# A change to a kernel

A Trainium2 kernel in Tile. Each change is traced through the code before it is run; then its result is given, and at the end why.

## The inputs

From the reference program:

~~~python
kernel_name = 'mk_conv_preact_d2_conv_nchw64_e1c7c7'
def setup_inputs(seed: int = 0):
    np.random.seed(seed)
    _w = jnp.asarray
    def _rec_inputs():
        import jax
        import jax.numpy as jnp
        _gk = jax.random.key(seed)
        x = -0.0006537 + 1.001 * jax.random.normal(jax.random.fold_in(_gk, 1), (4, 64, 96, 96), jnp.float32)
        return x
    x = _rec_inputs()
    def _L0_conv_setup():
        import jax, jax.numpy as jnp
        import numpy as np
        key = jax.random.key(seed)
        ks = jax.random.split(key, 10)
        B, C, H, W = (4, 64, 96, 96)
        C8 = C // 8
        R = C // 16
        s = 0.05
        return {'x': jax.random.normal(ks[0], (B, C, H, W), dtype=jnp.float32), 'wq': jax.random.normal(ks[1], (C8, C), dtype=jnp.float32) * s, 'bq': jnp.zeros((C8,), dtype=jnp.float32), 'wk': jax.random.normal(ks[2], (C8, C), dtype=jnp.float32) * s, 'bk': jnp.zeros((C8,), dtype=jnp.float32), 'wv': jax.random.normal(ks[3], (C, C), dtype=jnp.float32) * s, 'bv': jnp.zeros((C,), dtype=jnp.float32), 'ca_w1': jax.random.normal(ks[4], (R, C), dtype=jnp.float32) * s, 'ca_w2': jax.random.normal(ks[5], (C, R), dtype=jnp.float32) * s}
    _L0_conv_all = _L0_conv_setup()
    _L0_conv_in = {k: v for k, v in _L0_conv_all.items() if k in ('wq', 'bq', 'wk', 'bk', 'wv', 'bv', 'ca_w1', 'ca_w2', )}
    del _L0_conv_all
    def _L1_conv_setup():
        import jax, jax.numpy as jnp
        import numpy as np
        key = jax.random.key(seed)
        ks = jax.random.split(key, 5)
        B, C_in, C_out, H, W, k = (16, 64, 64, 256, 256, 16)
        scale = 1.0 / (C_in * C_out)
        return {'u': jax.random.normal(ks[0], (B, C_in, H, W), dtype=jnp.float32), 'W_pos_re': scale * jax.random.normal(ks[1], (C_in, C_out, k, k), dtype=jnp.float32), 'W_pos_im': scale * jax.random.normal(ks[2], (C_in, C_out, k, k), dtype=jnp.float32), 'W_neg_re': scale * jax.random.normal(ks[3], (C_in, C_out, k, k), dtype=jnp.float32), 'W_neg_im': scale * jax.random.normal(ks[4], (C_in, C_out, k, k), dtype=jnp.float32)}
    _L1_conv_all = _L1_conv_setup()
    _L1_conv_in = {k: v for k, v in _L1_conv_all.items() if k in ('W_pos_re', 'W_pos_im', 'W_neg_re', 'W_neg_im', )}
    del _L1_conv_all
    return {
        "x": x,
        "L0_conv_wq": _L0_conv_in["wq"],
        "L0_conv_bq": _L0_conv_in["bq"],
        "L0_conv_wk": _L0_conv_in["wk"],
        "L0_conv_bk": _L0_conv_in["bk"],
        "L0_conv_wv": _L0_conv_in["wv"],
        "L0_conv_bv": _L0_conv_in["bv"],
        "L0_conv_ca_w1": _L0_conv_in["ca_w1"],
        "L0_conv_ca_w2": _L0_conv_in["ca_w2"],
        "L1_conv_W_pos_re": _L1_conv_in["W_pos_re"],
        "L1_conv_W_pos_im": _L1_conv_in["W_pos_im"],
        "L1_conv_W_neg_re": _L1_conv_in["W_neg_re"],
        "L1_conv_W_neg_im": _L1_conv_in["W_neg_im"],
    }
~~~

## The kernel

This version passes the check below. Parts that the changes do not touch are left out, as marked.

~~~python
from contextlib import ExitStack
import concourse.bass as bass
import concourse.tile as tile
from concourse import mybir
from concourse._compat import with_exitstack
F32 = mybir.dt.float32
F32R = mybir.dt.float32r
AF = mybir.ActivationFunctionType
ALU = mybir.AluOpType
AX = mybir.AxisListType
PSUM = bass.MemoryType.PSUM
P = 128
B, C, H, W = 4, 64, 96, 96
N = H * W
NPAIR = B // 2
C8 = C // 8
R = C // 16
KW = 16
KH = 32
NB = 512
NBLK = N // NB
NCH = N // P
TILES = 2 * NCH
SIZE, HEAD = 7, 3
DIRECT = 7
AHEAD = 6 * SIZE
ALL = NPAIR * NBLK * TILES
ENGINES = {mybir.EngineType.PE, mybir.EngineType.Activation, mybir.EngineType.DVE}
LAG = 8
SIDE = 4
U = KH * KW * 4
UPAD = 4 * SIDE
STRIP = 8 * W
SQ = 32
NSQ = H // SQ
NSTRIP = N // STRIP
ADDED = (6, 8, 10)
GN_EPS = 1e-5
QK = 4 * C8
FIRST = {"wq": P, "wk": P, "wv": P + QK, "pav": P, "bq": 1, "bk": 1, "low": 2, "nhalf": 1,
         "bv": P, "bqk": QK}
SECOND = {"w1": 2 * R, "w2": P, "ident": P, "fw": 2 * KW, "fh": 4 * KH, "gh": 2 * H, "gw": 4 * W}
PLACE, _at = {}, 0
for _name, _n in {**FIRST, **SECOND}.items():
    PLACE[_name] = slice(_at, _at + _n)
    _at += _n
NCONST = _at
NFIRST = sum(FIRST.values())
NSLOT = 6
NLATE = 3 * NSQ * P
@with_exitstack
def tile_kernel(ctx: ExitStack, tc: tile.TileContext, x, cst, late, spec, out):
# ... lines 53 to 55 left out
    const = ctx.enter_context(tc.tile_pool(name="const", bufs=1))
    xpool = ctx.enter_context(tc.tile_pool(name="xpool", bufs=1))
    small = ctx.enter_context(tc.tile_pool(name="small", bufs=2))
    dram = ctx.enter_context(tc.tile_pool(name="dram", bufs=1, space=bass.MemoryType.DRAM))
    cs = const.tile([P, NCONST], F32, tag="cs", name="cs")
    xs = []
    for p in range(NPAIR):
        xt = xpool.tile([P, N], F32, tag=f"x{p}", name=f"x{p}")
        for s in range(9):
            cols = bass.ts(s, N // 9)
            queue = nc.scalar if p == 0 and s % 2 else nc.sync
            queue.dma_start(xt[:, cols], xf[bass.ts(p, P), cols])
        if p == 0:
# ... lines 69 to 71 left out
    vT = xpool.tile([P, NCH, P], F32, tag="vT", name="vT")
    def named(name, rows=P):
        return cs[:rows, PLACE[name]]
    pav, nhalf, low_sb, ident = named("pav"), named("nhalf"), named("low"), named("ident")
    turn = [0]
    def evacuate(dst, src):
        turn[0] ^= 1
        if turn[0]:
            nc.vector.tensor_copy(dst, src)
        else:
            nc.scalar.copy(dst, src)
    def group_stats(stats, bank, name):
        mv = small.tile([P, 2], F32, tag=f"mv_{name}", name=f"mv_{name}", bufs=1)
        mr = small.tile([P, 2], F32, tag=f"mr_{name}", name=f"mr_{name}")
        t = small.tile([P, 1], F32, tag="t", name=f"t_{name}")
        def first():
            nc.vector.bn_aggr(mv, stats.rearrange("p s k -> p (s k)"))
        def second():
            pm = bank(f"pm_{name}")
            nc.tensor.matmul(pm[:, 0:1], pav, mv[:, 0:1], start=True, stop=True)
            nc.vector.tensor_copy(mr[:, 0:1], pm[:, 0:1])
            d = small.tile([P, 1], F32, tag="d", name=f"d_{name}")
            nc.vector.tensor_tensor(d, mv[:, 0:1], mr[:, 0:1], ALU.subtract)
            nc.vector.scalar_tensor_tensor(t, d, d, mv[:, 1:2], ALU.mult, ALU.add)
        def third():
            pv = bank(f"pv_{name}")
            last = nc.tensor.matmul(pv[:, 0:1], pav, t, start=True, stop=True)
            ve = small.tile([P, 1], F32, tag="ve", name=f"ve_{name}")
            nc.vector.tensor_scalar(ve, pv[:, 0:1], GN_EPS, None, ALU.add)
            nc.gpsimd.tensor_tensor(mr[:, 1:2], ve, nhalf, ALU.pow)
            return last
        return mr, [first, second, third], mv
    def normalize(dst, src, mr):
        nc.vector.tensor_scalar(dst, src, mr[:, 0:1], mr[:, 1:2], ALU.subtract, ALU.mult)
    class Layer1:
        def __init__(self, p, gate, bank, move, queues):
            self.p, self.gate, self.bank, self.move, self.queues = p, gate, bank, move, queues
            self.vd = dram.tile([KH, 32, KW * C], F32, tag=f"vd{p}", name=f"vd_{p}")
            self.vt = None
        def combine(self, s, old):
            cols = bass.ts(s, STRIP)
            nc.vector.scalar_tensor_tensor(xs[self.p][:, cols], xs[self.p][:, cols], self.gate,
                                           old, ALU.mult, ALU.add)
        def spread(self, mr):
            p = self.p
            self.rs = small.tile([P, 3, 2], F32, tag="rs", name=f"rs_{p}")
# ... lines 118 to 124 left out
            m = small.tile([P, 2], F32, tag="m", name=f"m_{p}")
# ... lines 126 to 129 left out
        def constant_mode(self):
            for part in range(2):
                rows = bass.ts(part, C)
                at = self.ut[rows, 2 * part:2 * part + 2]
                nc.vector.tensor_tensor(at, at, self.rs[rows, 2, :], ALU.add)
# ... lines 135 to 176 left out
    class Hidden(Layer1):
        def __init__(self, p, gate, bank, move, work):
            super().__init__(p, gate, bank, move, (nc.sync,) * 3)
            self.work = work
            self.stats = small.tile([P, 2 * NSTRIP, 6], F32, tag="stats1", name=f"stats1_{p}")
            self.olds, self.xts, self.ah = {}, {}, None
            self.xd = dram.tile([NSTRIP, P, STRIP], F32, tag=f"xd{p}", name=f"xd_{p}")
            self.ad = dram.tile([H, 2 * KW, P], F32, tag=f"ad{p}", name=f"ad_{p}")
            self.zd = dram.tile([H, 2 * KW, 2, C], F32, tag=f"zd{p}", name=f"zd_{p}")
        def more_room(self):
            room = self.work.tile([P, 2 * KW * P], F32, tag="ah", name=f"room_{self.p}")
            rooms = [room[:, bass.ts(i, KW * C)] for i in range(4)]
            self.wts = (self.wts + rooms[:3]) * (KH // 8)
            self.place_of_vt = lambda: rooms[3]
        def fetch(self, s):
            p = self.p
            self.olds[s] = self.work.tile([P, STRIP], F32, tag="old", bufs=2, name=f"old_{p}_{s}")
            nc.sync.dma_start(self.olds[s], xf[bass.ts(p, P), bass.ts(s, STRIP)])
        def result(self, s, x1d):
            cols, old = bass.ts(s, STRIP), self.olds[s]
            if s + 1 < NSTRIP:
                self.fetch(s + 1)
            self.combine(s, old)
            nc.sync.dma_start(x1d[:, cols], xs[self.p][:, cols])
            nc.vector.transpose(old, xs[self.p][:, cols])
            nc.sync.dma_start(self.xd[s], old)
            for i in (2 * s, 2 * s + 1):
                nc.vector.bn_stats(self.stats[:, i, :], xs[self.p][:, bass.ts(i, STRIP // 2)])
        def turned(self, s):
            self.xts[s] = self.work.tile([W, STRIP // W * P], F32, tag="xT", bufs=2,
                                         name=f"xT_{self.p}_{s}")
            for n in range(NSQ):
                nc.sync.dma_start(
                    self.xts[s][bass.ts(n, SQ), :].rearrange("w (h k c) -> w h k c", k=4, c=SQ),
                    self.xd[s].rearrange("(k w) (h n c) -> n w h k c", k=4, n=NSQ, c=SQ)[n])
        def stats_steps(self):
            mr, steps, _ = group_stats(self.stats, self.bank, f"l1_{self.p}")
            return steps + [lambda: self.spread(mr)]
        def along_w(self, m):
# ... lines 216 to 220 left out
            ae = self.work.tile([P, NB], F32, tag="ae", bufs=2, name=f"ae_{self.p}_{m}")
            self.move(ae, pa)
            if self.ah is None:
                self.ah = self.work.tile([P, 2 * KW * P], F32, tag="ah", name=f"ah_{self.p}")
# ... lines 225 to 231 left out
        def along_h(self, b):
# ... lines 233 to 245 left out
            t = self.work.tile([P, NB], F32, tag="ae", bufs=2, name=f"t_{self.p}_{b}")
# ... lines 247 to 254 left out
        def weights(self, rows):
            for h in rows:
                nc.sync.dma_start(self.wts[h], spec[h])
        def back_h(self, e, half, b):
            first = e * KW + half * (KW // 2)
            ks, rows = slice(first, first + KW // 2), bass.ts(b, 2 * KH)
            pz = self.bank(f"pz_{self.p}_{b}_{e}_{half}")
            nc.tensor.matmul(pz[:H, :], named("gh")[rows, bass.ts(e, H)],
                             self.vt[rows, bass.ts(half, KW // 2 * C)], start=True, stop=True)
            zt = self.work.tile([P, NB], F32, tag="ae", bufs=2, name=f"zt_{self.p}_{b}_{first}")
            self.move(zt[:H, :], pz[:H, :])
            nc.sync.dma_start(self.zd[:, ks, b, :],
                                     zt[:H, :].rearrange("h (k o) -> h k o", o=C))
            if b == 1:
                for j in range(4):
                    nc.sync.dma_start(
                        self.z[32 * j + first:32 * j + first + KW // 2, :, :],
                        self.zd[j::4, ks, :, :].rearrange("h k b o -> k h (b o)"))
        def back_w(self, i, x1d):
            s = i // 2
            cols = bass.ts(s, STRIP)
            if i % 2 == 0:
                self.old = self.work.tile([P, STRIP], F32, tag="old", bufs=2,
                                          name=f"x1_{self.p}_{s}")
                nc.sync.dma_start(self.old, x1d[:, cols])
            py = self.bank(f"py_{self.p}_{i}")
            for b in range(2):
                nc.tensor.matmul(py[bass.ts(b, C), :4 * W], self.z[:, i, bass.ts(b, C)],
                                 named("gw"), start=True, stop=True)
            o = self.old[:, bass.ts(i % 2, 4 * W)]
            nc.vector.tensor_tensor(o, py[:, :4 * W], o, ALU.add)
            if i % 2:
                nc.sync.dma_start(outf[bass.ts(self.p, P), cols], self.old)
    with tc.tile_pool(name="work", bufs=1) as work, \
            tc.tile_pool(name="kv", bufs=1) as kvp, \
            tc.tile_pool(name="q", bufs=2) as qp, \
            tc.tile_pool(name="att", bufs=1) as attp, \
            tc.tile_pool(name="ps_s", bufs=1, space=PSUM) as ps_s:
        banks = ps_s.tile([P, 8, NB], F32, tag="banks", name="banks")
        spare = [0]
        at = attp.tile([P, 14, NB], F32, tag="at", name="at")
        kT = kvp.tile([P, NBLK, NB // 2], F32R, tag="kT", name="kT")
        split = [dram.tile([NBLK, QK, 3, NB], F32, tag=f"qk{p}", name=f"qk_{p}") for p in range(NPAIR)]
        def bank_a(name):
            return banks[:, spare[0], :]
        def halves(src, bias, name):
            shape = [P, src.shape[-1]]
            u = qp.tile(shape, F32, tag="turned", name=f"full_{name}")
            h = qp.tile(shape, F32R, tag="t", name=f"high_{name}", bufs=1)
            nc.vector.tensor_scalar(u, src, bias, None, ALU.add)
            nc.vector.tensor_copy(h, u)
            return u, h
        projected = [None]
        attended = [None]
        mark = [None]
        def low_or_high(dst, u, h, is_low):
            mark[0] = nc.vector.scalar_tensor_tensor(dst, h.bitcast(F32), is_low, u,
                                                     ALU.mult, ALU.add)
        def later(step):
            with tc.issue_after(mark[0].ins):
                step()
        def keys(p, s):
            pp = bank_a(f"pk_{p}_{s}")
            for e in range(2):
                cols = bass.ts(e, P // 2)
                projected[0] = nc.tensor.matmul(
                    pp[cols, :NB // 2], named("wk")[:, cols],
                    xs[p][:, bass.ts(2 * s + e, NB // 2)], start=True, stop=True)
            ku, kh = halves(pp[:, :NB // 2], named("bk"), f"k_{p}_{s}")
            low_or_high(kT[:, s, :], ku, kh, low_sb[:, 1:2])
        def values_of(p, s, width=P + QK):
            pp = banks[:, spare[0]:spare[0] + 2, :2 * width].rearrange(
                "p h (a m) -> p h a m", a=2)
            src = xs[p][:, bass.ts(s, NB)].rearrange("p (a m h) -> p a h m", a=2, h=2)
            for h in range(2):
                for a in range(2):
                    for e in range(2):
                        projected[0] = nc.tensor.matmul(
                            pp[bass.ts(e, P // 2), h, a, :], src[:, a, h, bass.ts(e, P // 2)],
                            named("wv")[:, :width], start=True, stop=True)
            def values():
                nc.vector.tensor_tensor(
                    vT[:, 4 * s:4 * s + 4, :].rearrange("p (h a) m -> p h a m", h=2),
                    pp[:, :, :, :P],
                    named("bv").unsqueeze(1).unsqueeze(1).to_broadcast([P, 2, 2, P]), ALU.add)
            if width == P:
                return values()
            u = qp.tile([P, 2, 2, QK], F32, tag="u", name=f"u_{p}_{s}", bufs=1)
            t = qp.tile([P, 3, 2, 2, QK], F32R, tag="t", name=f"t_{p}_{s}", bufs=1)
            nc.vector.tensor_tensor(
                u, pp[:, :, :, P:].rearrange("p h a m -> p a h m"),
                named("bqk").unsqueeze(1).unsqueeze(1).to_broadcast([P, 2, 2, QK]), ALU.add)
            values()
            of = u.rearrange("p a h (b t o) -> p t b (a h) o", b=2, t=2)
            pieces = [(of[:, 1, b].unsqueeze(3).to_broadcast([P, 4, C8, 2]),
                       t[:, b].rearrange("p a h (l o y) -> p l (a h) o y", l=2, y=2))
                      for b in range(2)]
            pieces += [(of[:, 0].rearrange("p b k o -> p k b o"),
                        t[:, 2].rearrange("p a h (b o l) -> p l (a h) b o", b=2, l=2))]
            for whole, to in pieces:
                nc.vector.tensor_copy(to[:, 0], whole)
                nc.vector.tensor_tensor(to[:, 1], whole, to[:, 0].bitcast(F32), ALU.subtract)
            turned = qp.tile([P, 3, 2, NB // 8], F32, tag="turned", name=f"turned_{p}_{s}")
            nc.vector.transpose(turned.rearrange("p k a (m h) -> p (k a) h m", h=2),
                                t.rearrange("p k a h m -> p (k a) h m").bitcast(F32))
            for g in range(4):
                nc.sync.dma_start(
                    split[p][s].rearrange("r k (a g m) -> g r (k a) m", a=2, g=4)[g],
                    turned[bass.ts(g, QK)].rearrange("r k a m -> r (k a) m"))
        def known_keys(p, s):
            for r in range(4):
                nc.sync.dma_start(
                    kT[bass.ts(r, QK), s, :].bitcast(F32),
                    split[p][s][:, r % 2, bass.ts(r // 2, NB // 2)])
        def queries(p, n):
            q = qp.tile([P, NB], F32R, tag="q", name=f"q_{p}_{n}")
            for i in range(8):
                nc.sync.dma_start(
                    q[bass.ts(i, QK // 2), :].bitcast(F32),
                    split[p][n][bass.ts(i // 2 % 2, QK // 2), 2, :])
            return q
        def first_queries():
            pq = bank_a("pq_first")
            projected[0] = nc.tensor.matmul(pq, named("wq"), xs[0][:, :NB], start=True, stop=True)
            qu, qh = at[:, 12, :], at[:, 13, :].bitcast(F32R)
            nc.vector.tensor_scalar(qu, pq, named("bq"), None, ALU.add)
            nc.vector.tensor_copy(qh, qu)
            q = qp.tile([P, NB], F32R, tag="q", name="q_first")
            low_or_high(q, qu, qh, low_sb[:, 0:1])
            return q
        def energies(t):
            for i in range(total[t] - sizes[t], total[t]):
                r = 32 * (i % 4)
                nc.tensor.matmul(banks[:, bank_of(i), :],
                                 kT[r:r + 32, i % TILES // 8, :].rearrange(
                                     "r (m h) -> r h m", h=2)[:, i // 4 % 2],
                                 ask[i // TILES][r:r + 32, :], start=True, stop=True)
        def bank_of(i):
            return order[burst[i]][i - total[burst[i]] + sizes[burst[i]]]
        def parts(t):
            head = heads[t]
            for lo, part in ((0, order[t][:head]), (head, order[t][head:])):
                if part:
                    yield 7 * (t % 2) + lo, min(part), len(part)
        def place(i):
            of, bank, _ = next(p for p in parts(burst[i]) if p[1] <= bank_of(i) < p[1] + p[2])
            return of + bank_of(i) - bank
        def sigmoids(t):
            for of, bank, n in parts(t):
                nc.scalar.activation(at[:, of:of + n, :], banks[:, bank:bank + n, :], AF.Sigmoid)
        def values_times(t):
            h = done[t - 1] if t else 0
            while h < done[t]:
                n = 1 if h % 2 or h + 1 == done[t] else 2
                yield h // 2, slice(h % 2 * NB // 2, (h % 2 + n) * NB // 2)
                h += n
        def attend(items):
            for pair, cols in items:
                n, j = divmod(pair, NCH)
                acc = banks[:, 7 - n % 2 * 7, :]
                for b in range(2):
                    half = slice(b * C, (b + 1) * C)
                    attended[0] = nc.tensor.matmul(
                        acc[half, cols], vT[:, j, half], at[:, place(2 * pair + b), cols],
                        start=(j == 0), stop=(j == NCH - 1 and cols.stop == NB))
                if j == NCH - 1 and cols.stop == NB:
                    p, m = divmod(n, NBLK)
                    blk = xs[p][:, bass.ts(m, NB)]
                    nc.vector.scalar_tensor_tensor(blk, acc, 1.0, blk, ALU.mult, ALU.add,
                                                   accum_out=sums[p][:, m:m + 1])
                    mark[0] = nc.vector.tensor_reduce(maxs[p][:, m:m + 1], blk, AX.X, ALU.max)
        def stats_of(p):
            stats = small.tile([P, NBLK, 6], F32, tag="stats", name=f"stats0_{p}")
            mr, steps, mv = group_stats(stats, bank_a, f"l0_{p}")
            each = [lambda s=s: nc.vector.bn_stats(stats[:, s, :], xs[p][:, bass.ts(s, NB)])
                    for s in range(NBLK)]
            norm = [lambda s=s: normalize(xs[p][:, bass.ts(s, NB)], xs[p][:, bass.ts(s, NB)], mr)
                    for s in range(NBLK)]
            return each + steps, norm, mv
        sums = [small.tile([P, NBLK], F32, tag=f"sums{p}", name=f"sums_{p}") for p in range(2)]
        maxs = [small.tile([P, NBLK], F32, tag=f"maxs{p}", name=f"maxs_{p}") for p in range(2)]
        def after(p):
            f = small.tile([P, 2], F32, tag="f", name=f"f_{p}")
            hid = small.tile([2 * R, 2], F32, tag="hid", name=f"hid_{p}")
            gate = small.tile([P, 1], F32, tag="gate", name=f"gate_{p}")
            def means():
                tot = small.tile([P, 1], F32, tag="tot", name=f"tot_{p}")
                nc.vector.tensor_reduce(tot, sums[p], AX.X, ALU.add)
                nc.vector.tensor_scalar(f[:, 0:1], tot, 1.0 / N, None, ALU.mult)
                nc.vector.tensor_reduce(f[:, 1:2], maxs[p], AX.X, ALU.max)
            def hidden():
                ph = bank_a(f"ph_{p}")
                nc.tensor.matmul(ph[:2 * R, 0:2], named("w1"), f, start=True, stop=True)
                nc.vector.tensor_scalar(hid, ph[:2 * R, 0:2], 0.0, None, ALU.max)
            def gates():
                pg = bank_a(f"pg_{p}")
                projected[0] = nc.tensor.matmul(pg[:, 0:2], named("w2", 2 * R), hid,
                                                start=True, stop=True)
                gsum = small.tile([P, 1], F32, tag="gsum", name=f"gsum_{p}")
                nc.vector.tensor_reduce(gsum, pg[:, 0:2], AX.X, ALU.add)
                nc.scalar.activation(gate, gsum, AF.Sigmoid)
            return gate, [means, hidden, gates], f
        def warm(s, n=NB):
            return nc.tensor.matmul(banks[:, 7, :n], xs[0][:, s * NB:s * NB + P], xs[0][:, s * NB:s * NB + n],
                                    start=True, stop=True)
        each, norm0, _ = stats_of(0)
        for s, step in enumerate(each):
            last = step()
            if s < NBLK:
                warm(s, NB // 2)
        with tc.issue_after(last.ins):
            warm(NBLK - 3)
        def warm_behind():
            with tc.issue_after(projected[0].ins):
                warm(NBLK - 1, NB // 2)
        norm0[0]()
        norm0[1]()
        spare[0] = 2
        keys(0, 0)
        warm_behind()
        spare[0] = 3
        q = first_queries()
        warm_behind()
        spare[0] = 0
        values_of(0, 0, P)
        warm_behind()
        together, alone, ends = {}, {}, {}
        def end(t, step):
            ends.setdefault(t, []).append(step)
        chain, ready, started = [], [0], [0]
        def follow(own, step, wait=1, since=0):
            chain.append((own, step, wait, since))
        early = []
        def fetch():
            held = xpool.tile([P, N], F32, tag="x0", name="w_early")
            early.extend(held[:, bass.ts(i, KW * C)] for i in range(9))
            for i, w in enumerate(early):
                nc.gpsimd.dma_start(w, spec[NSLOT + i])
        def second_layer(first):
            gate, steps, _ = after(0)
            end(first + 1, steps[0])
            for step in steps[1:]:
                follow(True, step, 2)
            l1 = Hidden(0, gate, bank_a, lambda dst, src: nc.vector.tensor_copy(dst, src), work)
            x1d = dram.tile([P, N], F32, tag="x1", name="x1d")
            end(first + 3, lambda: l1.fetch(0))
            for s in range(NSTRIP):
                end(first + 7 + 6 * s, lambda s=s: l1.result(s, x1d))
                end(first + 9 + 6 * s, lambda s=s: l1.turned(s))
            for m in range(H // 16):
                follow(True, lambda m=m: l1.along_w(m), 1, 22 + 12 * m)
            stats = l1.stats_steps()
            follow(None, stats[0])
            for step in stats[1:]:
                follow(True, step, 2)
            def workspace():
                ws = xpool.tile([P, N], F32, tag="x0", name="ws")
                l1.ut = ws[:, :U + UPAD]
                rows = [ws[:, U + UPAD + KW * C * i:U + UPAD + KW * C * (i + 1)]
                        for i in range(6)]
                l1.wts = rows[:5]
                l1.vms = [rows[5]] * (KH // 4)
                l1.z = ws[:, U + UPAD:U + UPAD + 3072].rearrange("q (h m) -> q h m", m=P)
                l1.weights(range(5))
            def more_room():
                l1.more_room()
                l1.weights(range(5, 8))
                l1.constant_mode()
            def mixing(q, half):
                l1.mix(q, half)
                if half and q + 2 < KH // 4:
                    l1.weights(range(4 * q + 8, 4 * q + 12))
            follow(None, workspace)
            for b in range(2):
                follow(True, lambda b=b: l1.along_h(b), 2)
            follow(None, more_room)
            for q in range(KH // 4):
                for half in range(2):
                    follow(True, lambda q=q, half=half: mixing(q, half), 2)
            for i in range(8):
                follow(True, lambda i=i: l1.back_h(i // 4, i // 2 % 2, i % 2), 2 if i else 7)
            for i in range(H // 4):
                follow(False, lambda i=i: l1.back_w(i, x1d), 2 if i else 9)
            follow(None, fetch, 30)
        each, norm1, mv1 = stats_of(1)
        again = vT.rearrange("p j m -> p (j m)")
        kept = [TILES * (NPAIR * NBLK - 1) + 2 * (STRIP // P) * (s + 1) for s in range(NSTRIP)]
        ask, asked, known, valued, normal, renewed, again_at = {0: q}, 1, 2, 2, 3, 0, 0
        heads = [HEAD]
        sizes, total, order, done, block, edges = [5], [5], [list(range(2, 7))], [], [], set()
        way = 1
        together[-1] = [None]
        while len(done) < len(sizes):
            t, was = len(done), done[-1] if done else 0
            n = max(1, -(-was // TILES))
            edge = TILES * n
            crossing = edge < min(ALL, total[t] - 1)
            block.append(n if crossing else n - 1)
            if crossing:
                edges.add(t)
                for i in range(4):
                    if n >= 10 and 4 * (n - 10) + i < NBLK:
                        end(t + 2 + i, norm1[4 * (n - 10) + i])
                    if 4 * (n - 1) + i <= NBLK:
                        end(t + 2 + i, each[4 * (n - 1) + i])
                if n in (6, 7):
                    alone[t + 3] = each[NBLK + n - 5]
                if n == NBLK:
                    second_layer(t)
                    ready[0] = started[0] = t
            elif total[t] < ALL:
                steps = together.setdefault(t, [])
                if known < DIRECT and known <= (total[t] + 2 * SIZE - 1) // 8:
                    steps.append((1, lambda s=known: keys(0, s)))
                    known += 1
                while (valued < min(NBLK, (total[t] + 4 * SIZE - 1) // 8 + 1)
                       and sum(n for n, _ in steps) <= 2):
                    steps.append((2, lambda s=valued: values_of(0, s)))
                    if valued >= DIRECT:
                        end(t, lambda s=valued: known_keys(0, s))
                    valued += 1
                while normal < min(NBLK, valued + 2):
                    end(t, norm0[normal])
                    normal += 1
                if renewed < NBLK and was >= TILES * (NBLK - 1) + 8 * (renewed + 1):
                    steps.append((2, lambda s=renewed: values_of(1, s)))
                    end(t, lambda s=renewed: known_keys(1, s))
                    renewed += 1
                if asked < NPAIR * NBLK and total[t] + AHEAD >= TILES * asked:
                    end(t, lambda n=asked: ask.update({n: queries(n // NBLK, n % NBLK)}))
                    asked += 1
                while chain and not steps and t not in alone:
                    own, step, wait, since = chain[0]
                    if t < max(ready[0] + wait, started[0] + since):
                        break
                    if own:
                        alone[t] = step
                    elif own is None:
                        end(t, step)
                    else:
                        steps.append((1, step))
                    ready[0] = t
                    chain.pop(0)
            if total[t] == ALL:
                done.append(ALL)
                break
            few = crossing or t in alone
            free = range(1, 7) if few else range(7) if block[t] % 2 == 0 else range(1, 8)
            if crossing:
                way = 1 if n % 2 else -1
            elif together.get(t - 1):
                way = -way
            heads.append(max(HEAD, sum(size for size, _ in together.get(t, ()))))
            order.append(list(free)[::way][:ALL - total[t]])
            sizes.append(len(order[-1]))
            total.append(total[t] + sizes[-1])
            to = was + sizes[-1]
            if to > total[t] - to % 2:
                to = max(total[-1] - LAG, min(to, total[t] - total[t] % 2))
            done.append(max(edge + 2, to) if crossing else min(edge, to))
            while again_at < NSTRIP and done[t] >= kept[again_at]:
                end(t, lambda s=again_at: nc.sync.dma_start(
                    again[:, bass.ts(s, STRIP)], xf[bass.ts(1, P), bass.ts(s, STRIP)]))
                again_at += 1
        T = len(sizes)
        for s in range(again_at, NSTRIP):
            end(T - 1, lambda s=s: nc.sync.dma_start(
                again[:, bass.ts(s, STRIP)], xf[bass.ts(1, P), bass.ts(s, STRIP)]))
        burst = [t for t, size in enumerate(sizes) for _ in range(size)]
        assert not chain and renewed == NBLK and asked == NPAIR * NBLK
        energies(0)
        sigmoids(0)
        later(norm0[2])
        spare[0] = 7
        keys(0, 1)
        spare[0] = 0
        values_of(0, 1)
        with tc.manual_schedule(engines=ENGINES):
            put_off = []
            for t in range(T):
                if t + 1 < T:
                    energies(t + 1)
                if t in alone:
                    spare[0] = block[t] % 2 * 7
                    alone[t]()
                items = list(values_times(t))
                old = sum(1 for pair, _ in items if t and 2 * pair < total[t - 1])
                attend(items[:old])
                if t + 1 < T:
                    sigmoids(t + 1)
                at_work = next((i for i in range(old, len(items)) if sum(
                    c.stop - c.start for _, c in items[:i]) >= (heads[min(t + 1, T - 1)] + 1) * NB // 2), len(items))
                attend(items[old:at_work])
                i = 0
                for size, step in together.get(t, ()):
                    spare[0] = min(order[t + 1][i:i + size])
                    i += size
                    step()
                attend(items[at_work:])
                put_off += ends.get(t, [])
                if t + 1 not in edges:
                    for step in put_off:
                        step()
                    put_off = []
        spare[0] = 7
        gate, steps, f = after(1)
        with tc.issue_after(attended[0].ins):
            for n in (NB, NB // 2):
                nc.tensor.matmul(banks[:, 3, :n], cs[:, :P], cs[:, :n], start=True, stop=True)
        for step in steps:
            step()
    with tc.tile_pool(name="tail", bufs=1, reuse_waits="tile") as tail, \
            ExitStack() as banks:
        def psum(name, bufs=1):
            return banks.enter_context(
                tc.tile_pool(name=name, bufs=bufs, space=PSUM, reuse_waits="tile"))
        def place_of(tag, name):
            return tail.tile([P, KW * C], F32, tag=tag, name=name)
        def weight(tag, h):
            wts[h] = place_of(tag, f"w_{h}")
            nc.gpsimd.dma_start(wts[h], spec[h])
        wts = {NSLOT + i: w for i, w in enumerate(early)}
        for h in range(NSLOT - 4):
            weight(f"w{h}", h)
        lc = tail.tile([P, NLATE], F32, tag="late", name="lc")
        nc.gpsimd.dma_start(lc, late)
        fw = lc[:, :NSQ * P]
        fh = lc[:, NSQ * P:3 * NSQ * P].rearrange("q (s m) -> q s m", s=2)
        w_mid = tail.tile([P, 4 * KW * C], F32, tag="z", name="w_mid")
        for i in range(4):
            wts[NSLOT - 4 + i] = w_mid[:, bass.ts(i, KW * C)]
            nc.gpsimd.dma_start(wts[NSLOT - 4 + i], spec[NSLOT - 4 + i])
        def occupy(n, behind, pool):
            pd = pool.tile([P, NB], F32, tag="idle", name=f"idle_{behind.ins.name}")
            with tc.issue_after(behind.ins):
                for _ in range(n):
                    nc.tensor.matmul(pd, cs[:, :P], cs[:, :NB], start=True, stop=True)
        small_bank = psum("ps_m")
        l1 = Layer1(1, gate, lambda name: small_bank.tile([P, NB], F32, tag="m", name=name),
# ... lines 694 to 699 left out
        less = small.tile([P, 1], F32, tag="less", name="less")
        nc.vector.tensor_scalar(less, mv[:, 0:1], -1.0, None, ALU.mult)
        squares = small.tile([P, NSTRIP], F32, tag="squares", name="squares")
        pa_bank, pu_bank = psum("ps_w"), psum("ps_u")
        pu = [pu_bank.tile([P, NB], F32, tag=f"u{b}", name=f"pu_{b}") for b in range(2)]
# ... lines 705 to 709 left out
        for s in range(NSTRIP):
# ... lines 711 to 718 left out
            if i == 0:
                pa = pa_bank.tile([P, 2 * NB], F32, tag="a", name=f"pa_{n}", bufs=2)
# ... lines 721 to 740 left out
        var = small.tile([P, 1], F32, tag="var", name="var")
# ... lines 742 to 756 left out
        l1.ut = tail.tile([P, U + UPAD], F32, tag="u", name="u_1")
# ... lines 758 to 773 left out
        l1.vms = [tail.tile([P, KW * C], F32, tag="vm", bufs=4, name=f"vm_{q}")
# ... lines 775 to 777 left out
        l1.bank = lambda name: mix_bank.tile([P, NB], F32, tag="v", name=name, bufs=7)
# ... lines 779 to 785 left out
        pz = [[pz_bank.tile([P, NB], F32, tag=f"z{b}{i}", name=f"pz_{b}_{i}") for i in range(4)]
# ... lines 787 to 795 left out
        z = tail.tile([P, P, SQ], F32, tag="z", name="z_1")
# ... lines 797 to 803 left out
        HG = 4
        rows_of = x1.rearrange("q (j g m) -> q g j m", j=NSQ, m=HG * W)
        for g in range(SQ // HG):
            py = py_bank.tile([P, NSQ, NB], F32, tag="y", name=f"py_{g}")
# ... lines 808 to 817 left out
def _constants(l0):
    import numpy as np
    kh = np.r_[0:KH // 2, H - KH // 2:H]
# ... lines 821 to 828 left out
    def put(name, what, rows=slice(0, P)):
        a[rows, PLACE[name]] = what
    for name, w, bias in (("wq", "wq", "bq"), ("wk", "wk", "bk")):
# ... lines 832 to 846 left out
    put("bv", np.tile(l0["bv"], 2)[None, :])
# ... lines 848 to 854 left out
    put("gh", np.tile(np.concatenate(gh, 1), (2, 1)))
# ... lines 856 to 858 left out
    for c, s in ((ch, sh), (sh, -ch)):
        for n in range(NSQ):
            rows = slice(n * SQ, (n + 1) * SQ)
            m = np.concatenate([np.kron(np.eye(2), c[rows]), np.kron(np.eye(2), s[rows])], 1)
            b.append(np.tile(m, (2, 1)))
    return a, np.concatenate(b, 1).astype(np.float32)
def kernel(**inputs):
# ... lines 866 to 881 left out
    for name, a in sent.items():
        arrays[f"in_{name}_dram"] = np.ascontiguousarray(a)
        args.append(nc.dram_tensor(f"in_{name}_dram", a.shape, mybir.dt.from_np(a.dtype),
                                   kind="ExternalInput").ap())
    args.append(nc.dram_tensor("out_0_dram", (B, C, H, W), F32, kind="ExternalOutput").ap())
# ... lines 887 to 891 left out
~~~

## The check

Each version is built for the chip and then run in the instruction-level simulator with its race detector on. The run must end, and the outputs must be finite and agree with the reference within bounds. A version can fail by a data race, a semaphore race, a deadlock, NaN or inf, wrong values, a read of memory that it has not written, or a refusal by the build. The simulator fills memory that was never written with NaN and refuses most reads of bytes that still belong to an earlier tile. Tile gives a tile its slot at its first write; tiles of one tag take their slots in the order in which the code first writes them, while other ready work may be reordered; a deadlock over slots is found when the kernel is built. The race detector takes semaphore waits and drains, with what follows from them, as order. Queue order serves between TensorE's matmuls and transposes, except in the row-tile case below; on another engine it does not order a compute instruction's write after an earlier compute instruction's read, whatever the distance. It also counts as data races, when nothing orders them, two engines on one PSUM bank and 32-partition quadrant, reads included; two matmuls from different row tiles of one tiling mode into one bank and quadrant; and two Pool instructions in which different Q7 cores both read or both write the same 16 partitions, the cores being counted from each operand's start partition. A wait on an engine's compute instruction covers its earlier compute instructions. Most reads of SBUF or PSUM bytes last written under another tensor's name are refused, padding included.

## Change 1, to the kernel above

~~~diff
--- before.py
+++ after.py
@@ -21,8 +21,8 @@
 NBLK = N // NB
 NCH = N // P
 TILES = 2 * NCH
-SIZE, HEAD = 7, 3
-DIRECT = 7
+SIZE, HEAD = 7, 4
+DIRECT = 9
 AHEAD = 6 * SIZE
 ALL = NPAIR * NBLK * TILES
 ENGINES = {mybir.EngineType.PE, mybir.EngineType.Activation, mybir.EngineType.DVE}
@@ -293,17 +293,10 @@
         banks = ps_s.tile([P, 8, NB], F32, tag="banks", name="banks")
         spare = [0]
         at = attp.tile([P, 14, NB], F32, tag="at", name="at")
-        kT = kvp.tile([P, NBLK, NB // 2], F32R, tag="kT", name="kT")
+        kT = kvp.tile([P, NBLK, 2, P], F32R, tag="kT", name="kT")
         split = [dram.tile([NBLK, QK, 3, NB], F32, tag=f"qk{p}", name=f"qk_{p}") for p in range(NPAIR)]
         def bank_a(name):
             return banks[:, spare[0], :]
-        def halves(src, bias, name):
-            shape = [P, src.shape[-1]]
-            u = qp.tile(shape, F32, tag="turned", name=f"full_{name}")
-            h = qp.tile(shape, F32R, tag="t", name=f"high_{name}", bufs=1)
-            nc.vector.tensor_scalar(u, src, bias, None, ALU.add)
-            nc.vector.tensor_copy(h, u)
-            return u, h
         projected = [None]
         attended = [None]
         mark = [None]
@@ -320,8 +313,16 @@
                 projected[0] = nc.tensor.matmul(
                     pp[cols, :NB // 2], named("wk")[:, cols],
                     xs[p][:, bass.ts(2 * s + e, NB // 2)], start=True, stop=True)
-            ku, kh = halves(pp[:, :NB // 2], named("bk"), f"k_{p}_{s}")
-            low_or_high(kT[:, s, :], ku, kh, low_sb[:, 1:2])
+            shape = [P, NB // 2]
+            u = qp.tile(shape, F32, tag="turned", name=f"full_k_{p}_{s}")
+            nc.vector.tensor_scalar(u.rearrange("p (h m) -> p m h", h=2),
+                                    pp[:, :NB // 2].rearrange("p (m h) -> p m h", h=2),
+                                    named("bk"), None, ALU.add)
+            def rest():
+                h = qp.tile(shape, F32R, tag="t", name=f"high_k_{p}_{s}", bufs=1)
+                nc.vector.tensor_copy(h, u)
+                low_or_high(kT[:, s, :, :].rearrange("p h m -> p (h m)"), u, h, low_sb[:, 1:2])
+            return rest
         def values_of(p, s, width=P + QK):
             pp = banks[:, spare[0]:spare[0] + 2, :2 * width].rearrange(
                 "p h (a m) -> p h a m", a=2)
@@ -338,34 +339,39 @@
                     pp[:, :, :, :P],
                     named("bv").unsqueeze(1).unsqueeze(1).to_broadcast([P, 2, 2, P]), ALU.add)
             if width == P:
-                return values()
+                values()
+                return None
             u = qp.tile([P, 2, 2, QK], F32, tag="u", name=f"u_{p}_{s}", bufs=1)
-            t = qp.tile([P, 3, 2, 2, QK], F32R, tag="t", name=f"t_{p}_{s}", bufs=1)
             nc.vector.tensor_tensor(
                 u, pp[:, :, :, P:].rearrange("p h a m -> p a h m"),
                 named("bqk").unsqueeze(1).unsqueeze(1).to_broadcast([P, 2, 2, QK]), ALU.add)
             values()
-            of = u.rearrange("p a h (b t o) -> p t b (a h) o", b=2, t=2)
-            pieces = [(of[:, 1, b].unsqueeze(3).to_broadcast([P, 4, C8, 2]),
-                       t[:, b].rearrange("p a h (l o y) -> p l (a h) o y", l=2, y=2))
-                      for b in range(2)]
-            pieces += [(of[:, 0].rearrange("p b k o -> p k b o"),
-                        t[:, 2].rearrange("p a h (b o l) -> p l (a h) b o", b=2, l=2))]
-            for whole, to in pieces:
-                nc.vector.tensor_copy(to[:, 0], whole)
-                nc.vector.tensor_tensor(to[:, 1], whole, to[:, 0].bitcast(F32), ALU.subtract)
-            turned = qp.tile([P, 3, 2, NB // 8], F32, tag="turned", name=f"turned_{p}_{s}")
-            nc.vector.transpose(turned.rearrange("p k a (m h) -> p (k a) h m", h=2),
-                                t.rearrange("p k a h m -> p (k a) h m").bitcast(F32))
-            for g in range(4):
-                nc.sync.dma_start(
-                    split[p][s].rearrange("r k (a g m) -> g r (k a) m", a=2, g=4)[g],
-                    turned[bass.ts(g, QK)].rearrange("r k a m -> r (k a) m"))
+            def rest():
+                t = qp.tile([P, 3, 2, 2, QK], F32R, tag="t", name=f"t_{p}_{s}", bufs=1)
+                of = u.rearrange("p a h (b t o) -> p t b (a h) o", b=2, t=2)
+                pieces = [(of[:, 1, b].unsqueeze(3).to_broadcast([P, 4, C8, 2]),
+                           t[:, b].rearrange("p a h (l o y) -> p l (a h) o y", l=2, y=2))
+                          for b in range(2)]
+                pieces += [(of[:, 0].rearrange("p b k o -> p k b o"),
+                            t[:, 2].rearrange("p a h (b o l) -> p l (a h) b o", b=2, l=2))]
+                for whole, to in pieces:
+                    nc.vector.tensor_copy(to[:, 0], whole)
+                    nc.vector.tensor_tensor(to[:, 1], whole, to[:, 0].bitcast(F32), ALU.subtract)
+                turned = qp.tile([P, 3, 2, NB // 8], F32, tag="turned", name=f"turned_{p}_{s}")
+                nc.vector.transpose(turned.rearrange("p k a (m h) -> p (k a) h m", h=2),
+                                    t.rearrange("p k a h m -> p (k a) h m").bitcast(F32))
+                for g in range(4):
+                    nc.sync.dma_start(
+                        split[p][s].rearrange("r k (a g m) -> g r (k a) m", a=2, g=4)[g],
+                        turned[bass.ts(g, QK)].rearrange("r k a m -> r (k a) m"))
+            return rest
         def known_keys(p, s):
+            come = work.tile([P, STRIP], F32, tag="old", bufs=2, name=f"come_{p}_{s}")[:, :NB // 2]
             for r in range(4):
-                nc.sync.dma_start(
-                    kT[bass.ts(r, QK), s, :].bitcast(F32),
-                    split[p][s][:, r % 2, bass.ts(r // 2, NB // 2)])
+                nc.gpsimd.dma_start(come[bass.ts(r, QK), :],
+                                    split[p][s][:, r % 2, bass.ts(r // 2, NB // 2)])
+            return lambda: nc.vector.tensor_copy(
+                kT[:, s, :, :], come.rearrange("p (m h) -> p h m", h=2))
         def queries(p, n):
             q = qp.tile([P, NB], F32R, tag="q", name=f"q_{p}_{n}")
             for i in range(8):
@@ -386,8 +392,7 @@
             for i in range(total[t] - sizes[t], total[t]):
                 r = 32 * (i % 4)
                 nc.tensor.matmul(banks[:, bank_of(i), :],
-                                 kT[r:r + 32, i % TILES // 8, :].rearrange(
-                                     "r (m h) -> r h m", h=2)[:, i // 4 % 2],
+                                 kT[r:r + 32, i % TILES // 8, i // 4 % 2, :],
                                  ask[i // TILES][r:r + 32, :], start=True, stop=True)
         def bank_of(i):
             return order[burst[i]][i - total[burst[i]] + sizes[burst[i]]]
@@ -470,7 +475,7 @@
         norm0[0]()
         norm0[1]()
         spare[0] = 2
-        keys(0, 0)
+        keys(0, 0)()
         warm_behind()
         spare[0] = 3
         q = first_queries()
@@ -481,6 +486,10 @@
         together, alone, ends = {}, {}, {}
         def end(t, step):
             ends.setdefault(t, []).append(step)
+        def arrive(t, p, s):
+            come = []
+            end(t, lambda: come.append(known_keys(p, s)))
+            end(t + 2, lambda: come[0]())
         chain, ready, started = [], [0], [0]
         def follow(own, step, wait=1, since=0):
             chain.append((own, step, wait, since))
@@ -541,9 +550,20 @@
         kept = [TILES * (NPAIR * NBLK - 1) + 2 * (STRIP // P) * (s + 1) for s in range(NSTRIP)]
         ask, asked, known, valued, normal, renewed, again_at = {0: q}, 1, 2, 2, 3, 0, 0
         heads = [HEAD]
-        sizes, total, order, done, block, edges = [5], [5], [list(range(2, 7))], [], [], set()
+        sizes, total, order, done, block, edges = [5], [5], [[4, 5, 6, 3, 2]], [], [], set()
         way = 1
-        together[-1] = [None]
+        def bank_order(few, odd, n):
+            if way < 0:
+                odd = not odd
+            if few:
+                a = [4, 5, 6, 3, 2, 1]
+            elif not odd:
+                a = [4, 5, 6, 3, 2, 1, 0]
+            elif 0 < n < HEAD:
+                a = [5, 6, 7, 4, 3, 2, 1]
+            else:
+                a = [4, 5, 6, 7, 3, 2, 1]
+            return a if way > 0 else [7 - bank for bank in a]
         while len(done) < len(sizes):
             t, was = len(done), done[-1] if done else 0
             n = max(1, -(-was // TILES))
@@ -567,18 +587,18 @@
                 if known < DIRECT and known <= (total[t] + 2 * SIZE - 1) // 8:
                     steps.append((1, lambda s=known: keys(0, s)))
                     known += 1
-                while (valued < min(NBLK, (total[t] + 4 * SIZE - 1) // 8 + 1)
+                while (valued < min(NBLK, (total[t] + 5 * SIZE - 1) // 8 + 1)
                        and sum(n for n, _ in steps) <= 2):
                     steps.append((2, lambda s=valued: values_of(0, s)))
                     if valued >= DIRECT:
-                        end(t, lambda s=valued: known_keys(0, s))
+                        arrive(t, 0, valued)
                     valued += 1
                 while normal < min(NBLK, valued + 2):
                     end(t, norm0[normal])
                     normal += 1
                 if renewed < NBLK and was >= TILES * (NBLK - 1) + 8 * (renewed + 1):
                     steps.append((2, lambda s=renewed: values_of(1, s)))
-                    end(t, lambda s=renewed: known_keys(1, s))
+                    arrive(t, 1, renewed)
                     renewed += 1
                 if asked < NPAIR * NBLK and total[t] + AHEAD >= TILES * asked:
                     end(t, lambda n=asked: ask.update({n: queries(n // NBLK, n % NBLK)}))
@@ -599,13 +619,11 @@
                 done.append(ALL)
                 break
             few = crossing or t in alone
-            free = range(1, 7) if few else range(7) if block[t] % 2 == 0 else range(1, 8)
-            if crossing:
-                way = 1 if n % 2 else -1
-            elif together.get(t - 1):
+            if together.get(t - 1):
                 way = -way
-            heads.append(max(HEAD, sum(size for size, _ in together.get(t, ()))))
-            order.append(list(free)[::way][:ALL - total[t]])
+            beside = sum(size for size, _ in together.get(t, ()))
+            heads.append(HEAD - 1 if 0 < beside < HEAD else HEAD)
+            order.append(bank_order(few, block[t] % 2, beside)[:ALL - total[t]])
             sizes.append(len(order[-1]))
             total.append(total[t] + sizes[-1])
             to = was + sizes[-1]
@@ -626,9 +644,9 @@
         sigmoids(0)
         later(norm0[2])
         spare[0] = 7
-        keys(0, 1)
+        keys(0, 1)()
         spare[0] = 0
-        values_of(0, 1)
+        values_of(0, 1)()
         with tc.manual_schedule(engines=ENGINES):
             put_off = []
             for t in range(T):
@@ -645,12 +663,16 @@
                 at_work = next((i for i in range(old, len(items)) if sum(
                     c.stop - c.start for _, c in items[:i]) >= (heads[min(t + 1, T - 1)] + 1) * NB // 2), len(items))
                 attend(items[old:at_work])
-                i = 0
+                i, put_by = 0, []
                 for size, step in together.get(t, ()):
+                    if size == 2 and i > 1:
+                        put_by.pop(0)()
                     spare[0] = min(order[t + 1][i:i + size])
                     i += size
+                    put_by += [step() or (lambda: None)]
+                attend(items[at_work:])
+                for step in put_by:
                     step()
-                attend(items[at_work:])
                 put_off += ends.get(t, [])
                 if t + 1 not in edges:
                     for step in put_off:
~~~

### Trace

1. The diff in order.
 - `HEAD` 3→4, `DIRECT` 7→9: sizes of the sigmoid parts, and which key blocks come from `keys`.
 - `kT` becomes `[P, NBLK, 2, P]`, the same bytes. `halves` goes.
 - `keys` writes `u` (tag "turned") permuted to (h m); `rest` writes `h` (tag "t") and `kT`.
 - `values_of` defers the split, transpose and `split` DMAs into `rest`.
 - `known_keys` stages in `come` (tag "old", work pool) by gpsimd DMA; a DVE copy fills `kT`.
 - `energies` indexes the new layout. The pre-loop calls run `rest` at once.
 - `arrive` loads at t and copies at t+2.
 - `bank_order` replaces the ranges; the rules for `way` and `heads` change.
 - Values lead by `5 * SIZE`.
 - The main loop gains `put_by`.

2. Layout. Does `kT` keep its meaning? The old read took `"r (m h) -> r h m"[:, i // 4 % 2]`, and the new one takes `i // 4 % 2, :`. `keys` reads `pp` as (m h) and writes `u` as (h m), both viewed [P,128,2]. `rest` is elementwise and its destination is flattened as (h m). `known_keys` copies `come` from "(m h)" to "h m". The halves agree. Storing to F32R rounds values that `rest` had already put in an F32R tile `t`, so nothing new is lost. The DVE copy has one SBUF input. The four DMAs cover 4×32 partitions and 256 columns, all that the copy reads.

3. Totals. N=9216, NBLK=18, NCH=72, TILES=144, ALL=5184. Totals run 5, 12, 19, 26, 33, 40, 47, 54, 61, 68, 75, ...

4. Is each direct key block in `kT`, in program order, before `energies` reads it? Loop t issues `energies(t + 1)` first and `rest` last.
 - Keys 2 in loop 0: tile 16 is in burst 2, issued in loop 1.
 - Keys 3 in loop 1: tile 24 is in burst 3, loop 2.
 - Keys 5 in loop 4: tile 40 is in burst 6, loop 5.
 - Keys 8 in loop 7: tile 64 is in burst 9, loop 8.
 In general the first t with total+13 ≥ 8s has total+6 < 8s, so burst t+1 ends before tile 8s. This holds for every direct block.

5. Is the two-burst delay too late for blocks 9 to 17? Values by loop: t=0:2, 1:3, 2:4, 3:5 and 6, 4:7, 5:8, 6:9, 7:10, 8:11, then one per loop up to 14:17.
 - s=9 is copied at the end of loop 8; tile 72 is in burst 10, issued in loop 9.
 - s=10: end of loop 9; tile 80 is in burst 11, loop 10.
 - s=11: end of loop 10; tile 88 is in burst 12, loop 11.
 - s=13: end of loop 12; tile 104 is in burst 15, loop 14.
 - s=17: end of loop 16; tile 136 is in burst 19, loop 18.
 The first edge needs total above 145, later than all of these, so `put_off` delays none of them. The margin is one loop for the first three and holds.

6. Pair 1. A renewal needs `was` ≥ 2448+8(s+1), so pair 0's last tiles of block s are already asked, and the later copy cannot overwrite keys still wanted. Block 0 is copied some two bursts after `was` reaches 2456, while tile 2592 is many bursts off. Block 17 comes just after 2592, and tile 2728 is some nineteen bursts off. Neither side is violated.

7. Are the xs blocks normalised before the earlier values? `normal` runs up to `valued + 2`. Loop 0 ends with norms 3 and 4, loop 1 with 5, loop 2 with 6. Loop 3 reads 5 and 6, and loop 4 reads 7, normalised at the end of loop 3. Nothing is read early.

8. Can the "old" tag deadlock? Loads at 6, 7, 8 have copies at 8, 9, 10. In `ends[8]` the copy of load 6 was appended at plan 6, before load 8 at plan 8, so two slots suffice.
 Near T0, the crossing that calls `second_layer`, `fetch(0)` is in `ends[T0+3]`, ahead of the copy from a load at T0+1. It may wait for a slot, but it sits on the sync queue. The freeing copy is on DVE and waits for its Pool-queue load, earlier kT reads and the DVE work written before it, none of which needs the blocked fetch. The first `result` is at T0+7, after the last copies. An edge's `put_off` keeps list order. No cycle forms.

9. Source of `come`: `split` is written by sync DMAs in `rest`, run from `put_by` before `put_off += ends.get(t, [])`. The gpsimd read therefore follows in program order, on a tracked DRAM tile. The Trainium skill's DMA page says that queues do not order a DMA behind another's write; Tile's dependency on that tile supplies the semaphore wait.

10. Bank lists, against the contiguity that `parts` needs.
 - Even, way 1: [4,5,6,3,2,1,0]; head 4 is 3–6, rest 0–2; head 3 is 4–6, rest 0–3.
 - Odd: [4,5,6,7,3,2,1], or [5,6,7,4,3,2,1] with head 3.
 - Few: [4,5,6,3,2,1].
 - Reversed way flips `odd` and maps to 7−bank: even gives [3,2,1,0,4,5,6], or [2,1,0,3,4,5,6] with head 3; odd gives [3,2,1,4,5,6,7].
 Each part is contiguous, also when truncated, and the accumulator bank (7 for even, 0 for odd) is never listed. `order[0]` = [4,5,6,3,2] splits into 3–6 and 2. `at` gets at most 7 slots per parity. Burst sizes are as before, so the consumption lag is unchanged.

11. Do two values in one burst collide? In loop 3, burst 4 comes after flips following the steps of loops 0, 1 and 2, so `way` is −1. The list is [3,2,1,0,4,5,6]: pairs 2–3 and 0–1. In the even way 1 case the second slice is [6,3], so banks 3 and 4, and 4 repeats. `values()` and the `u` add have already read bank 4, the banks belong to a tracked tile, and all of burst t+1 has passed `sigmoids`. The Trainium skill's PSUM page makes any two engines on one bank and quadrant a collision, so this needs a wait; Tile's dependency supplies it. That closes as a cost only.

12. Single-buffer tags. "u": `if size == 2 and i > 1: put_by.pop(0)()` runs the first values' `rest` before the second `u` is written. With keys then values, i is 1 and nothing pops, but keys uses "turned" and not "u". Their rests then run in order, `h` before `t` in the single "t" slot. "turned" has two slots: the key's `u` and the value's turned tile. `back_w` returns None, replaced by a no-op lambda. `values_of(0, 0, P)` returns None and is not called again.

13. Remaining names: dropping `together[-1]` only keeps `way` at 1 for t=0, where `.get(-1)` gives None. `later(norm0[2])` finds `mark[0]` set by `first_queries`. No footprint grows: `come` fits in a [P, STRIP] slot, `h` in `t`'s.

14. Weighing. No step left a fault. The riskiest access is the delayed copy into `kT` for blocks 9 to 11; `end(t + 2, lambda: come[0]())` lands one loop before the first read. The shared "old" slots come next, freed by a DVE copy that never waits on the blocked fetch. The forecast is a pass.

Verdict before the run: it passes the check (chance of passing: 83 in 100).

### Result

The version passed the check. It also gave the right result on a Trainium2 chip.

## Why change 1 passed

A near version deadlocked:

~~~text
DeadlockException: Deadlock detected!
Tile ws_9626 (needed by I-9627, InstDMACopy from kernel.py::257) is waiting for a slot of tag 'x0' of pool 'xpool' (bufs=1); all of that tag's slots are held by x0_67.
Tile u_0_6_426 (needed by I-427, InstTensorTensor from kernel.py::345) is waiting for a slot of tag 'u' of pool 'q' (bufs=1); all of that tag's slots are held by u_0_5_415.
Tile q_0_2_1368 (needed by I-1369, InstDMACopy from kernel.py::378) is waiting for a slot of tag 'q' of pool 'q' (bufs=2); all of that tag's slots are held by q_0_1_966, q_first_178.
If the tiles on a line above must be live at the same time, raise bufs= for their tag or give some of them another tag.
[cut]
~~~

From that version to this one:

~~~diff
--- before.py
+++ after.py
@@ -23,5 +23,5 @@
 TILES = 2 * NCH
 SIZE, HEAD = 7, 4
-DIRECT = 7
+DIRECT = 9
 AHEAD = 6 * SIZE
 ALL = NPAIR * NBLK * TILES
@@ -490,5 +490,5 @@
             come = []
             end(t, lambda: come.append(known_keys(p, s)))
-            end(t + 3, lambda: come[0]())
+            end(t + 2, lambda: come[0]())
         chain, ready, started = [], [0], [0]
         def follow(own, step, wait=1, since=0):
@@ -588,5 +588,5 @@
                     steps.append((1, lambda s=known: keys(0, s)))
                     known += 1
-                while (valued < min(NBLK, (total[t] + 4 * SIZE - 1) // 8 + 1)
+                while (valued < min(NBLK, (total[t] + 5 * SIZE - 1) // 8 + 1)
                        and sum(n for n, _ in steps) <= 2):
                     steps.append((2, lambda s=valued: values_of(0, s)))
@@ -666,5 +666,5 @@
                 i, put_by = 0, []
                 for size, step in together.get(t, ()):
-                    if len(put_by) > 1:
+                    if size == 2 and i > 1:
                         put_by.pop(0)()
                     spare[0] = min(order[t + 1][i:i + size])
~~~

The easiest break is two `values_of` steps in one burst. Each writes `u`, a tag with `bufs=1`, and the first `u` is read by its deferred `rest`. Loop 3 is the first such case: no `keys` step is due, since (26+13)//8 = 4 is below 5, so values 5 and 6 share the burst. Before the second, `size == 2 and i > 1` holds (i is 2), and `put_by.pop(0)()` issues the first `rest`, so the slot's last reader precedes the new write.

The near version tested `len(put_by) > 1`. Its limit in loop 3 is (26+27)//8+1 = 7, so it pairs 5 and 6 as well. There `put_by` holds one entry before the second step, nothing pops, and the first `rest` is issued only after the second write. The message names that pair: `u_0_6_426` (needed by I-427) waits for a slot held by `u_0_5_415`. The `x0` and `q` lines are likely work stuck behind it.

The deciding rule, from the code and the message, is that on an engine whose order `tc.manual_schedule` fixes, as VectorE's here, a single-slot tile's last reader must be issued before the next tile's first write. The near version's other differences show no failure of their own in this message. By count, though, its `t + 3` with `DIRECT = 7` copies key block 7 (loaded in loop 4) at the end of loop 7, after `energies(8)` at the start of that loop has read tile 56; the build stopped at the deadlock, so this was not run.

The trace in hindsight. The forecast was right. Step 12 decided it: it quoted `if size == 2 and i > 1: put_by.pop(0)()` and tied it to the single `u` slot, the line the near version lacks. Recounted: values 5 and 6 in loop 3; tile 72 in burst 10 against a copy at the end of loop 8; tile 136 in burst 19 against loop 16; banks 2–3 and 0–1 in burst 4. Step 14 ranked the delayed `kT` copy above the `u` slot, though the near run shows the latter breaking. The pass settles for the checker the `kT` order and the "old" slots of steps 5 and 8; the chip run also gave the right result. Step 11's bank reuse rests on Tile's dependency, as stated there.

To carry over. When a change defers the last reader of a tile whose tag has one slot, find the trips where two such steps share a burst and check that the first reader is issued before the second tile's first write. Evaluate the guard with the actual list length at that point.
